# A change to a kernel

A Trainium2 kernel in raw Bass. Each change is traced through the code before it is run; then its result is given, and at the end why.

## The inputs

The reference program's inputs, by name, type and shape:

~~~text
x: float32 [32, 256, 256]
ctx_2048: float32 [32, 77, 512]
g_xattn: float32 [1]
g_ffn: float32 [1]
L0_xattn_w_qkv: float32 [768, 256]
L0_xattn_w_proj: float32 [256, 256]
L0_xattn_b_proj: float32 [256]
L0_ffn_router_gate: float32 [256, 8]
L0_ffn_gate_w: float32 [8, 256, 1024]
L0_ffn_up_w: float32 [8, 256, 1024]
L0_ffn_down_w: float32 [8, 1024, 256]
~~~

## The kernel

This version passes the check below. Parts that the changes do not touch are left out, as marked.

~~~python
import concourse.bass as bass
from concourse import mybir
from contextlib import ExitStack
F32, F16, BF16, I32, U16 = mybir.dt.float32, mybir.dt.float16, mybir.dt.bfloat16, mybir.dt.int32, mybir.dt.uint16
ALU = mybir.AluOpType
ACT = mybir.ActivationFunctionType
AX = mybir.AxisListType.X
B, N, C, NC = 32, 256, 256, 77
H, D = 16, 16
NK = NC + N
T = B * N
E, I, K = 8, 1024, 2
CAP = int(1.25 * ((T * K + E - 1) // E))
TS = 256
REGION = T + TS
NT = T * K // TS + E - 1
HOLD = 6
BITS, CUTS = 30, 14
ROW = C + 4
WPIECE = 6 * 512
WS = 64.0
EPS = 1e-5
KP = 336
# ... lines 24 to 36 stand in the diff
    if isinstance(b.n, int):
        return sum(max(0, min(B, b.n + k)) for k in steps)
    return b.n * len(USES) + sum(steps)
class At:
    def __init__(self, n, half, par):
        self.n, self.half, self.par = n, half, par
    def shift(self, k):
        return At(self.n + k, self.half + (self.par + k) // 2, (self.par + k) % 2)
    def next(self):
# ... lines 46 to 50 left out
def due(b, h, slot):
    if slot % H != h:
        return None
    n = b.shift(-(slot // H))
    return None if isinstance(n.n, int) and not 0 <= n.n < B else n
def head_due(b, h, lag):
    s = (h - lag) % H
    n = due(b, h, s + lag)
    return n and (n, s)
def place(s):
    return s // 4, s % 4 // 2, s % 2
def settle(eng, waits_over):
    eng.sem_inc(waits_over, 1)
def wait(eng, sem, value):
    if isinstance(value, int) and value <= 0:
        return
    eng.wait_ge(sem, value)
def flamingo_block(nc, x, ctx_kT, ctx, g_xattn, g_ffn, wqkvT, wprojT, b_proj, router_w, gate_w, up_w, down_w, out):
    slots = nc.dram_tensor("slots", [E * REGION + TS, ROW], F32).ap()
    wsplit = nc.dram_tensor("wsplit", [4 * E, 128, WPIECE], F16).ap()
    q_turn = nc.dram_tensor("q_turn", [2, 8, D, 3, 2 * N], F16).ap()
    k_turn = nc.dram_tensor("k_turn", [2, 8, D, 3, 2 * KP], F16).ap()
    max_turn = nc.dram_tensor("max_turn", [2, 4, 2, 2 * N], F16).ap()
    ctx_stack = ExitStack()
    with ctx_stack:
        def sb(name, shape, dt=F32):
            return ctx_stack.enter_context(nc.sbuf_tensor(name, shape, dt))
        def sem(name):
            return ctx_stack.enter_context(nc.semaphore(name))
        bank = [ctx_stack.enter_context(nc.psum_tensor(f"pair{i}", [128, 2, 512], F32)) for i in range(2)]
        self_ps = ctx_stack.enter_context(nc.psum_tensor("self_ps", [128, 512], F32))
        ctx_ps = ctx_stack.enter_context(nc.psum_tensor("ctx_ps", [128, 512], F32))
        o_ps = ctx_stack.enter_context(nc.psum_tensor("o_ps", [128, 512], F32))
        misc = ctx_stack.enter_context(nc.psum_tensor("misc", [128, 512], F32))
        ident = sb("ident", [128, 128])
        tri = sb("tri", [128, 128], F16)
        ones16 = sb("ones16", [128, 128], F16)
        ones32 = sb("ones32", [128, 128])
        same_expert = sb("same_expert", [128, 128])
        iscr = sb("iscr", [128, 512], I32)
        iota8 = sb("iota8", [128, 8])
        region_at = sb("region_at", [128, 8])
        before = sb("before", [128, 8, 8])
        slot_num = sb("slot_num", [128, 2])
        tok_of = sb("tok_of", [128, 2])
        tokTi = sb("tokTi", [128, 512], I32)
# ... lines 97 to 109 stand in the diff
        xr = sb("xr", [128, 2, 2, 256])
        stats = sb("stats", [128, 2, 6])
        mv1 = sb("mv1", [128, 2, 2])
        mv2 = sb("mv2", [128, 2, 2])
        ve1 = sb("ve1", [128, 2])
        ve2 = sb("ve2", [128, 2])
        rs1 = sb("rs1", [128, 2])
        rs2 = sb("rs2", [128, 2])
        rden = sb("rden", [128, 16])
        row = sb("row", [128, 2, 2, ROW])
# ... lines 120 to 132 left out
        sel = sb("sel", [128, 2, 8], F16)
        seen = sb("seen", [128, 8], F16)
# ... lines 135 to 165 left out
        count = sb("count", [128, 1])
# ... lines 167 to 172 left out
        ckraw = sb("ckraw", [128, 2, 2, NC])
        xn = sb("xn", [128, 2, 256])
        xT = sb("xT", [128, 512])
        xTh = sb("xTh", [128, 2, 256], F16)
        xTl = sb("xTl", [128, 2, 256], F16)
        qf = sb("qf", [128, 512])
        kf = sb("kf", [128, 512])
        qs = sb("qs", [128, 2, 2, N], F16)
        ks = sb("ks", [128, 2, 2, KP], F16)
        negall = sb("negall", [128, 32])
        negs = sb("negs", [8, 2, 128], F16)
# ... lines 184 to 187 left out
        oTh = sb("oTh", [128, 2, 256], F16)
        oTl = sb("oTl", [128, 2, 256], F16)
        wst = sb("wst", [128, 2, 3, 512])
        wout = sb("wout", [128, 2, 6, 512], F16)
        wb0 = sb("wb0", [128, 4, WPIECE], F16)
        with ExitStack() as att_stack:
            def att(name, shape, dt=F32):
                return att_stack.enter_context(nc.sbuf_tensor(name, shape, dt))
            qst = att("qst", [128, 2, 4, 2, N], F16)
            kst = att("kst", [128, 2, 4, 2, KP], F16)
            p = att("p", [128, 8, 3, N])
        wb1 = sb("wb1", [128, 4, WPIECE], F16)
        wb = (wb0, wb1)
        xe = sb("xe", [128, 2, 2, ROW])
        eTh = sb("eTh", [128, 2, 2, TS], F16)
        eTl = sb("eTl", [128, 2, 2, TS], F16)
        sg = sb("sg", [128, 2, TS])
        h32 = sb("h32", [128, 2, TS])
        hh = sb("hh", [128, 4, TS], F16)
        hl = sb("hl", [128, 4, TS], F16)
# ... lines 208 to 222 left out
        s_const = sem("const_loaded")
        s_made = sem("const_made")
# ... lines 225 to 233 left out
        q_saved, k_saved = sem("q_saved"), sem("k_saved")
        q_stacked = [sem("q_stacked0"), sem("q_stacked1")]
        k_stacked = [sem("k_stacked0"), sem("k_stacked1")]
        max_saved = [sem("max_saved0"), sem("max_saved1")]
        max_in = [sem("max_rows_in0"), sem("max_rows_in1")]
# ... lines 239 to 250 left out
        scored, maxed = sem("scored"), sem("maxed")
        self_scored, ctx_scored, self_exp, ctx_exp = sem("self_scored"), sem("ctx_scored"), sem("self_exp"), sem("ctx_exp")
# ... lines 253 to 267 left out
        def v_view(par, k0, k1, rows=128):
            return va[0:rows, par, k0:k1, 0:H * (D + 1)].rearrange("p k (h d) -> p k h d", h=H)
        def head_rows(hp, n):
            return slice(64 * hp, 64 * hp + n)
# ... lines 272 to 283 left out
            def wait(self):
                self.eng.wait_ge(self.s, self.base + self.n)
            def rest(self):
                self.base, self.n = self.base + self.n, 0
        def batches(eng, body, chain=None):
            def part(n):
# ... lines 290 to 292 left out
            for n in range(-3, 5):
                part(n)
# ... lines 295 to 308 left out
            for n in range(B - 3, B + 3):
                part(n)
        def tiles(eng, body, chain=None):
            def part(*a):
# ... lines 313 to 315 left out
            for n in range(-1, HOLD + 1):
                part(at(n))
# ... lines 318 to 330 left out
            part(at(NT))
        block = ctx_stack.enter_context(nc.Block())
        @block.sync
        def _(sp):
# ... lines 335 to 340 left out
            def load_ctx_values(b):
                wait(sp, pv_done, 4 * (b.n - 1))
                sp.dma_start(v_view(b.par, 2, 3, NC)[:, 0, :, 0:D], ctx[bass.ds(b.n, 1), :, C:].rearrange("a k (h d) -> (a k) h d", h=H)
                             ).then_inc(s_cv[b.par], 16)
            def load_weights(b):
                e, q = b.n // 4, b.n % 4
                wait(sp, w_split, 3 * (b.n - 1))
                for k, w in enumerate((gate_w, up_w)):
# ... lines 349 to 358 left out
            def save_q(b):
                to = q_turn[b.par].rearrange("h d m n -> (h d) m n")
                sp.wait_ge(q_split, b.n + 1)
                sp.dma_start(to[:, 0:3:2], qs[:, 0].rearrange("p c n -> p (c n)").unsqueeze(1).to_broadcast([128, 2, 2 * N])
                             ).then_inc(q_saved, 16)
                sp.dma_start(to[:, 1], qs[:, 1].rearrange("p c n -> p (c n)")).then_inc(q_saved, 16)
            def save_k(b):
                to = k_turn[b.par].rearrange("h d m n -> (h d) m n")
                sp.wait_ge(k_split, b.n + 1)
                sp.wait_ge(ck_split, b.n + 1)
                settle(sp, sp_waits_over)
                sp.dma_start(to[:, 0:2], ks[:, 0].rearrange("p c n -> p (c n)").unsqueeze(1).to_broadcast([128, 2, 2 * KP])
                             ).then_inc(k_saved, 16)
# ... lines 372 to 378 stand in the diff
                    sp.dma_start(stacks[head_rows(hp, ROWS), b.par].rearrange("p a c n -> p a (c n)"),
                                 turn_[b.par].rearrange("(a h) d m n -> h (d m) a n", h=2)[hp]).then_inc(stacked[b.par], 16)
            def save_max(b, j):
                sp.wait_ge(emptied, use(b, f"neg{j}") + 1)
                sp.dma_start(max_turn[b.par, j].rearrange("h (r q) -> (h r) q", r=4), negs[:, j % 2]).then_inc(max_saved[j % 2], 16)
            def max_rows(b, j):
                sp.wait_ge(max_saved[j % 2], 32 * b.n + 16 * (j // 2) + 16)
                sp.dma_start(qst[MAXROW:MAXROW + 65:64, b.par, j].rearrange("h c n -> h (c n)"), max_turn[b.par, j]).then_inc(max_in[j % 2], 16)
            def load_residual(b):
                wait(sp, s_xst[b.par], 16 * b.half)
                wait(sp, row_ready, b.n - 1)
                sp.dma_start(xr[:, b.par], x[bass.ds(b.n, 1)].rearrange("a (t p) c -> p (a t) c", p=128)).then_inc(s_xr[b.par], 16)
            def store_x1(b):
                sp.wait_ge(emptied, use(b, "proj") + 1)
                sp.dma_start(out[bass.ds(b.n * N, N)].rearrange("(t p) c -> p t c", p=128), xr[:, b.par]).then_inc(s_xst[b.par], 16)
            sp.dma_start(wraw[:], wqkvT.rearrange("(k p) n -> p k n", p=128)).then_inc(s_const, 16)
            for a in range(4):
# ... lines 396 to 423 stand in the diff
                    if n := due(b, h, 5):
# ... lines 425 to 431 stand in the diff
            sp.dma_start(out[T:T + TS].rearrange("(s p) c -> p s c", p=128), padrow[:, :, 0:C]).then_inc(s_dummy, 16)
            sp.dma_start(slots[E * REGION:].rearrange("(s p) c -> p s c", p=128), padrow[:]).then_inc(s_dummy, 16)
            sp.wait_ge(s_dummy, 32)
            for par in (0, 1):
                sp.wait_ge(s_wst[par], 16 * B // 2)
                sp.wait_ge(s_xst[par], 16 * B // 2)
            sp.dma_start(wb[0][:], wsplit[0:4].rearrange("q p c -> p q c")).then_inc(s_guess, 16)
            sp.wait_ge(s_padi, 1)
# ... lines 440 to 476 left out
        def _(pool):
# ... lines 478 to 482 left out
                                     pattern=[[-1, 128]], channel_multiplier=1))
            chain(pool.affine_select(out=tri[:], in_=tri[:], compare_op=ALU.is_gt, fill=0.0, base=0,
                                     pattern=[[1, 128]], channel_multiplier=-1))
            chain(pool.memset(ones16[:], 1.0))
            chain(pool.memset(ones32[:], 1.0))
            chain(pool.memset(mhalf[:], -0.5))
            chain(pool.memset(seen[:], 0.0))
            chain(pool.memset(va[:], 1.0))
# ... lines 491 to 496 stand in the diff
            chain(pool.iota(iscr[:, 0:1], [[0, 1]], base=0, channel_multiplier=1))
            chain(pool.iota(iscr[:, 1:9], [[1, 8]], base=0, channel_multiplier=0))
            chain(pool.iota(iscr[:, 16:16 + NT + 1], [[1, NT + 1]], base=0, channel_multiplier=0))
            chain(pool.iota(iscr[:, 128:256], [[-1, 128]], base=128, channel_multiplier=1))
            chain(pool.iota(tokTi[:], [[16 * 128, 4], [1, 128]], base=0, channel_multiplier=0))
            pool.memset(padrow[:], 0.0).then_inc(s_pmade, 1)
            def scatter(b, c, t):
                if (c, t) == (0, 0):
                    pool.wait_ge(idx_ready, b.n + 1)
                    settle(pool, pool_waits_over)
                pool.indirect_dma_start(out=slots[:], out_offset=bass.IndirectOffsetOnAxis(ap=idx[:, b.par, c, t:t + 1], axis=0),
                                        in_=row[:, b.par, t], in_offset=None).then_inc(s_scat[b.par], 16)
            def split(high, low, src, made, done, count):
                pool.tensor_copy(high, src).then_inc(made, 1)
                pool.wait_ge(made, count)
                pool.tensor_tensor(low, src, high, ALU.subtract).then_inc(done, 1)
            def split_x(b):
                pool.wait_ge(emptied, use(b, "x") + 1)
                if not (isinstance(b.n, int) and b.n == 0):
                    pool.wait_ge(filled, use(b.prev(), "v") + 1)
                settle(pool, pool_waits_over)
                split(xTh[:].rearrange("p k t -> p (k t)"), xTl[:].rearrange("p k t -> p (k t)"), xT[:], x_high, x_split, b.n + 1)
            def split_q(b):
                pool.wait_ge(emptied, use(b, "q") + 1)
                wait(pool, q_saved, 32 * b.n)
                settle(pool, pool_waits_over)
                split(qs[:, 0].rearrange("p c n -> p (c n)"), qs[:, 1].rearrange("p c n -> p (c n)"), qf[:], q_high, q_split, b.n + 1)
            def split_k(b):
# ... lines 525 to 528 left out
                split(ks[:, 0, :, 0:N], ks[:, 1, :, 0:N], src, k_high, k_split, b.n + 1)
            def split_ctx_k(b):
                pool.wait_ge(s_ck[b.par], 16 * (b.half + 1))
                wait(pool, k_saved, 32 * b.n)
                settle(pool, pool_waits_over)
                split(ks[:, 0, :, N:NK], ks[:, 1, :, N:NK], ckraw[:, b.par], ck_high, ck_split, b.n + 1)
            def split_o(b):
                pool.wait_ge(emptied, use(b, "o") + 1)
                if not (isinstance(b.n, int) and b.n == 0):
                    pool.wait_ge(filled, use(b.prev(), "proj") + 1)
                settle(pool, pool_waits_over)
                split(oTh[:].rearrange("p k t -> p (k t)"), oTl[:].rearrange("p k t -> p (k t)"), oT[:], o_high, o_split, b.n + 1)
            def scale_weights(b, n):
                if n == 0:
                    pool.wait_ge(s_w[b.par], 48 * (b.half + 1))
                    settle(pool, pool_waits_over)
                pool.tensor_scalar(wst[:, b.par, n], wst[:, b.par, n], WS, None, ALU.mult).then_inc(w_scaled, 1)
            def low_weights(b, n):
                pool.wait_ge(w_high, 3 * b.n + n + 1)
# ... lines 548 to 566 stand in the diff
                    for k in range(3):
                        if n := due(b, h, W_SCALE[k]):
                            scale_weights(n, k)
                        if n := due(b, h, W_LOW[k]):
                            low_weights(n, k)
                    for k in range(4):
                        if n := due(b, h, SCATTER[k]):
                            scatter(n, k // 2, k % 2)
            batches(pool, body)
# ... lines 576 to 585 left out
            for n in range(HOLD):
                pool.wait_ge(held_scaled, n + 1)
                wait(pool, s_add, 32 * n)
                for s in (0, 1):
                    pool.indirect_dma_start(out=out[:], out_offset=bass.IndirectOffsetOnAxis(ap=toki_h[:, n, s:s + 1], axis=0),
                                            in_=held[:, n, s], in_offset=None, compute_op=ALU.add).then_inc(s_add, 16)
            add_tile(at(HOLD))
            with pool.Fori(HOLD // 2, (NT - 1) // 2) as i:
                for j in (1, 2):
# ... lines 595 to 601 stand in the diff
                act.wait_ge(filled, use(b, name) + 1)
                src = misc[0:rows, 0:cols]
                last = act.copy(dst, src) if scale is None else act.mul(dst, src, scale)
                last.then_inc(emptied, 1)
            def body(b):
                for h in range(H):
                    if bh := head_due(b, h, 0):
                        n, s = bh
                        g = n.n * H + s
                        act.wait_ge(self_scored, g + 1)
                        wait(act, pv_done, 4 * n.n + s // 4 - 1)
                        act.activation(p[:, s % 8, 0:2].rearrange("p k q -> p (k q)"), self_ps[:], ACT.Exp).then_inc(self_exp, 1)
                    if n := due(b, h, USES["x"] + 1):
                        wait(act, x_split, n.n)
                        take(n, "x", xT[:])
                    if n := due(b, h, USES["q"] + 1):
                        wait(act, q_split, n.n)
                        take(n, "q", qf[:])
                    if n := due(b, h, USES["k"] + 1):
                        wait(act, k_split, n.n)
                        take(n, "k", kf[:])
                    if n := due(b, h, USES["v"] + 1):
                        act.wait_ge(filled, use(n, "v") + 1)
                        wait(act, pv_done, 4 * (n.n - 1))
                        act.copy(v_view(n.par, 0, 2)[:, :, :, 0:D], misc[:].rearrange("p (t h d) -> p t h d", t=2, h=H)).then_inc(emptied, 1)
                    for j in range(4):
                        if n := due(b, h, USES[f"neg{j}"] + 1):
# ... lines 629 to 632 left out
                            take(n, f"neg{j}", negs[:, j % 2], rows=8, cols=128, scale=1.0 / MSCALE)
                    for g, slot in enumerate(OT_SLOT):
                        if n := due(b, h, slot):
                            act.wait_ge(pv_done, 4 * n.n + 2 * g + 2)
                            if g:
                                act.wait_ge(filled, use(n, "back0") + 1)
                            elif not (isinstance(n.n, int) and n.n == 0):
                                act.wait_ge(filled, use(n.prev(), "back1") + 1)
                            act.copy(oTs[:], o_ps[:]).then_inc(ot_out, 1)
                    if n := due(b, h, USES["o"] + 1):
                        wait(act, o_split, n.n)
                        take(n, "o", oT[:])
                    if n := due(b, h, USES["row"] + 1):
                        take(n, "row", xn2T[:].rearrange("p k t -> p (k t)"))
                    if n := due(b, h, USES["router"] + 2):
                        act.wait_ge(emptied, use(n, "router") + 1)
                        act.activation(ex[:], lg[:], ACT.Exp).then_inc(ex_ready, 1)
                    for k in range(3):
                        if n := due(b, h, W_HIGH[k]):
                            act.wait_ge(w_scaled, 3 * n.n + k + 1)
# ... lines 653 to 663 stand in the diff
                act.copy(eTh[:, t.par].rearrange("p k t -> p (k t)"), misc[:]).then_inc(et_hi, 1)
            def high(t, c):
                u = t.n * 8 + c
                act.wait_ge(mult_done, u + 1)
                act.copy(hh[:, c % 4], h32[:, c % 2]).then_inc(hhi_done, 1)
            def tile(t):
                first = isinstance(t.n, int) and t.n < 0
                last = isinstance(t.n, int) and t.n == NT
                if first:
                    return turned_high(t.next())
                for c in range(8):
                    if not last:
# ... lines 676 to 678 left out
                        act.activation(sg[:, c % 2], bank[c % 4 // 2][:, c % 2, 0:TS], ACT.Silu, scale=1.0 / WS).then_inc(silu_done, 1)
# ... lines 680 to 687 left out
        def _(pe):
            def mm(out_, l, r, start, stop, **kw):
                return pe.matmul(out_, l, r, start=start, stop=stop, **kw)
            def three(dst, lh, ll, rh, rl):
                for n, (l, r) in enumerate(((lh, rh), (ll, rh), (lh, rl))):
                    for k in (0, 1):
                        last = mm(dst, l(k), r(k), n == 0 and k == 0, n == 2 and k == 1)
                return last
            def turn(src, width=128):
                for k in (0, 1):
                    for t in (0, 1):
# ... lines 699 to 728 stand in the diff
            def values(b, a, k):
                last_head = b.n * H + 4 * a + 3
                if k == 0:
                    pe.wait_ge(self_exp, last_head + 1)
                    wait(pe, ot_out, 2 * b.n + a // 2)
# ... lines 734 to 740 stand in the diff
                for j in range(4):
                    at_ = ((j // 2) * 8 + a * 2 + j % 2) * (D + 1)
                    last = mm(o_ps[32 * j:32 * j + 32, (a % 2) * N:(a % 2) * N + N], va[0:n, b.par, k, at_:at_ + 32],
                              p[0:n, (4 * a + j) % 8, k], k == 0, k == 2)
                if k == 2:
                    last.then_inc(pv_done, 1)
            def step(b, name):
                wait(pe, emptied, use(b, name))
                if name == "x":
# ... lines 750 to 766 left out
                elif name.startswith("back"):
                    pe.wait_ge(ot_out, 2 * b.n + int(name[4]) + 1)
                    for t in (0, 1):
                        for u in (0, 1):
                            last = pe.transpose(misc[:, (t * 2 + u) * 128:(t * 2 + u) * 128 + 128],
                                                oTs[:, u * N + t * 128:u * N + t * 128 + 128], ident[:])
                elif name == "o":
                    last = turn(lambda t, c: o[:, t, c * 128:c * 128 + 128])
                elif name == "proj":
                    pe.wait_ge(o_split, b.n + 1)
                    for t in (0, 1):
                        dst = misc[:, t * 256:t * 256 + 256]
# ... lines 779 to 786 stand in the diff
                elif name == "router":
                    for t in (0, 1):
                        for c in (0, 1):
                            last = mm(misc[:, t * 8:t * 8 + 8], xn2T[:, c, t * 128:t * 128 + 128], rout[:, c, :], c == 0, c == 1)
                else:
                    pe.wait_ge(sel_ready, b.n + 1)
                    mm(misc[:, 0:8], tri[:], sel[:, 0], True, False)
                    mm(misc[:, 0:8], ones16[:], seen[:], False, True)
                    mm(misc[:, 8:16], tri[:], sel[:, 1], True, False)
                    mm(misc[:, 8:16], ones16[:], seen[:], False, False)
                    last = mm(misc[:, 8:16], ones16[:], sel[:, 0], False, True)
                last.then_inc(filled, 1)
            pe.wait_ge(s_made, 1)
# ... lines 800 to 809 stand in the diff
                                values(n, a, k)
                    for name, slot in USES.items():
                        if n := due(b, h, slot):
                            if name.startswith("neg"):
                                wait(pe, emptied, use(n, name))
                                turn_max(n, int(name[3]))
                            else:
                                step(n, name)
            batches(pe, body)
            pe.wait_ge(s_cnt_in, 1)
            mm(misc[:, 0:8], ones16[:], seen[:], True, True).then_inc(s_cnt, 1)
# ... lines 821 to 824 left out
            def search(u):
                if u <= BITS + CUTS:
                    pe.wait_ge(s_cnt_in, u + 2)
                    mm(self_ps[:, 0:1], same_expert[:], count[:], True, True).then_inc(s_count, 1)
                elif u == BITS + CUTS + 1:
                    pe.wait_ge(s_limin, 1)
                    mm(self_ps[:, 8:24], ones32[0:8, :], diag[:].rearrange("p a e -> p (a e)"), True, True).then_inc(s_lim, 1)
            def turn_tile(t):
                pe.wait_ge(s_xe[t.par], 16 * (t.half + 1))
                wait(pe, et_lo, t.n)
                turn(lambda s, c: xe[:, t.par, s, c * 128:c * 128 + 128]).then_inc(et_filled, 1)
            def weights(t, part, low, c, k=0):
                off = (low * 3 + part) * 512
                if part < 2:
# ... lines 839 to 842 left out
            def gate_up(t, c):
                u = t.n * 8 + c
                wait(pe, mult_done, u - 3)
                for part in (0, 1):
                    last = three(bank[c % 4 // 2][:, c % 2, part * TS:part * TS + TS],
                                 lambda k: weights(t, part, 0, c, k), lambda k: weights(t, part, 1, c, k),
                                 lambda k: eTh[:, t.par, k, :], lambda k: eTl[:, t.par, k, :])
                last.then_inc(gu_filled, 1)
            y_ps = (ctx_ps, o_ps)
            def down(t, c):
# ... lines 853 to 857 left out
                for s in (0, 1):
                    rows = slice(s * 128, s * 128 + 128)
                    dst = y_ps[t.par][:, s * 256:s * 256 + 256]
                    mm(dst, hh[:, c % 4, rows], weights(t, 2, 0, c), c == 0 and s == 0, False, skip_group_check=True)
                    mm(dst, hl[:, c % 4, rows], weights(t, 2, 0, c), False, False, skip_group_check=True)
                    last = mm(dst, hh[:, c % 4, rows], weights(t, 2, 1, c), False, c == 7, skip_group_check=True)
                if c == 7:
                    last.then_inc(y_filled, 1)
            def tile(t):
# ... lines 867 to 873 left out
                for c in range(8):
                    if not last:
                        if c == 0:
                            pe.wait_ge(et_lo, t.n + 1)
                            pe.wait_ge(s_wl[t.par], 16 * (t.half + 1))
# ... lines 879 to 891 left out
        def _(dve):
# ... lines 893 to 898 left out
            link(dve.tensor_scalar(iscr[:, 11:12], iscr[:, 0:1], 3, None, ALU.logical_shift_right))
            link(dve.tensor_copy(candf[:], iscr[:, 11:12]))
            link(dve.tensor_scalar(candf[:], candf[:], 128.0, None, ALU.mult))
            link(dve.tensor_copy(tokT[:], tokTi[:]))
            link(dve.tensor_scalar(tokT[:], tokT[:], candf[:, 0:1], None, ALU.add))
            link(dve.tensor_copy(iota8[:], iscr[:, 1:9]))
            link(dve.tensor_copy(tnum[:], iscr[:, 16:16 + NT + 1]))
            link(dve.tensor_scalar(iscr[:, 256:384], iscr[:, 128:256], 7, None, ALU.bitwise_and))
# ... lines 907 to 919 stand in the diff
            def norm_stats(step, src, mv, ve, ready):
                if step == 0:
                    for t in (0, 1):
                        settle(dve, dve_waits_over)
                        link.note(dve.bn_stats(stats[:, t], src[:, t]))
                    return
                link.wait()
                settle(dve, dve_waits_over)
                if step == 1:
# ... lines 929 to 932 left out
            def row_max(b, s):
                g = b.n * H + s
                a, c, hp = place(s)
                at_ = a * 8 + hp * 4 + c * 2
                dve.wait_ge(scored, g + 1)
                dve.tensor_reduce(negall[:, at_:at_ + 2], bank[s % 2][:, :, 0:NK], AX, ALU.max, negate=True).then_inc(maxed, 1)
            def o_evac(b, g, step):
# ... lines 940 to 945 left out
                dst = o[:, :, g * 128:g * 128 + 128].rearrange("p t (v d) -> p t v d", d=16)
                dve.tensor_tensor(dst, src[:, :, :, 0:16], bc(rden[:].rearrange("p (t v) -> p t v", t=2), 3, [128, 2, 8, 16]),
# ... lines 948 to 950 left out
            def route(b, step):
                par = b.par
                link.wait()
                if step == 0:
                    dve.tensor_tensor(lg[:], logits, bc(lmax[:], 2, [128, 2, 8]), ALU.subtract).then_inc(emptied, 1)
# ... lines 956 to 982 left out
                elif step == 11:
                    link.note(dve.scalar_tensor_tensor(den[:], pg[:, 0], 1e-9, pg[:, 1], ALU.add, ALU.add))
                    link.note(dve.tensor_reduce(row[:, par, :, C + 3:C + 4].rearrange("p t a -> p (t a)"), ohe[:], AX, ALU.add))
                    link.note(dve.tensor_copy(row[:, par, :, C], tok_of[:]))
                elif step == 12:
                    link.note(dve.reciprocal(den[:], den[:]))
                    link.note(dve.tensor_scalar(tok_of[:], tok_of[:], float(N), None, ALU.add))
                elif step == 13:
                    link.note(dve.tensor_tensor(row[:, par, :, C + 1:C + 3].rearrange("p t c -> p c t"), pg[:],
                                                bc(den[:], 1, [128, 2, 2]), ALU.mult))
                    link.note(dve.tensor_tensor(gall[:, bass.ds(2 * b.n, 2)], ohs[:], bc(den[:], 2, [128, 2, 8]), ALU.mult))
                elif step == 14:
                    dve.wait_ge(filled, use(b, "count") + 1)
                    dve.tensor_tensor(pos[:], logits, bc(region_at[:], 1, [128, 2, 8]), ALU.add).then_inc(emptied, 1)
                    link.note(dve.tensor_tensor(seen[:], seen[:], sel[:, 0], ALU.add))
                elif step == 15:
                    dve.wait_ge(emptied, use(b, "count") + 1)
                    link.note(dve.tensor_tensor(seen[:], seen[:], sel[:, 1], ALU.add))
                    for c in (0, 1):
                        link.note(dve.tensor_tensor(ohq[:, c], oh[:, c], pos[:], ALU.mult))
                elif step == 16:
# ... lines 1004 to 1019 stand in the diff
                    last.then_inc(xn_ready, 1)
# ... lines 1021 to 1043 stand in the diff
                    if quarter == part and (n := due(b, h, slot)):
                        for step in steps:
                            route(n, step)
            def body(b):
                for h in range(H):
                    for quarter in range(4):
                        between(b, h, quarter)
                        if quarter == 0 and (bs := head_due(b, h, M_LAG)):
                            row_max(*bs)
# ... lines 1053 to 1068 left out
            link(dve.tensor_tensor(tbase[:], tnum[:], tbase[:], ALU.subtract))
# ... lines 1070 to 1087 left out
            def counted(compare, src, limit):
                dve.tensor_scalar(gcmp[:], src, limit, 0.0, compare, ALU.add, accum_out=count[:]).then_inc(s_cnt_in, 1)
            def search(u, part):
                if not 0 <= u < 8 * HOLD:
                    return
                if part:
# ... lines 1094 to 1096 left out
                if 0 < u <= BITS and part == 0:
                    link.note(dve.tensor_scalar(keep_i[:], self_ps[:, 0:1], float(CAP), -1.0, ALU.is_ge, ALU.mult))
                elif 0 < u <= BITS and part == 1:
                    link.note(dve.tensor_tensor(keep_i[:], keep_i[:], bit[:], ALU.bitwise_and))
                elif 0 < u <= BITS and part == 2:
                    link.note(dve.tensor_tensor(thr[:], thr[:], keep_i[:], ALU.bitwise_or))
                    link.note(dve.tensor_scalar(bit[:], bit[:], 1, None, ALU.logical_shift_right))
                elif u < BITS and part == 3:
                    link.note(dve.tensor_tensor(cand[:], thr[:], bit[:], ALU.bitwise_or))
                elif u < BITS and part == 4:
                    counted(ALU.is_ge, gT[:], cand[:, 0:1].bitcast(F32))
                elif u == BITS and part == 4:
                    counted(ALU.is_gt, gT[:], thrf)
                elif u == BITS + 1 and part == 0:
                    link.note(dve.tensor_scalar(need[:], self_ps[:, 0:1], -1.0, float(CAP), ALU.mult, ALU.add))
                    link.note(dve.tensor_scalar(gcmp[:], gT[:], thrf, float(4 * T), ALU.not_equal, ALU.mult))
                elif u == BITS + 1 and part == 1:
                    link.note(dve.tensor_tensor(tokT[:], tokT[:], gcmp[:], ALU.add))
                elif BITS + 1 < u <= BITS + CUTS + 1 and part == 0:
                    link.note(dve.tensor_scalar(candf[:], self_ps[:, 0:1], need[:, 0:1], stepf[:, 0:1], ALU.is_le, ALU.mult))
                elif BITS + 1 < u <= BITS + CUTS + 1 and part == 1:
                    link.note(dve.tensor_tensor(cut[:], cut[:], candf[:], ALU.add))
                    link.note(dve.tensor_scalar(stepf[:], stepf[:], 0.5, None, ALU.mult))
                elif BITS < u <= BITS + CUTS and part == 3:
                    link.note(dve.tensor_tensor(candf[:], cut[:], stepf[:], ALU.add))
                elif BITS < u <= BITS + CUTS and part == 4:
                    counted(ALU.is_lt, tokT[:], candf[:, 0:1])
                elif u == BITS + CUTS + 1 and part == 3:
                    link.note(dve.tensor_scalar(diag[:, 0], ident[0:8, 0:8], thr[0:8, 0:1].bitcast(F32), None, ALU.mult))
                    dve.tensor_scalar(diag[:, 1], ident[0:8, 0:8], cut[0:8, 0:1], None, ALU.mult).then_inc(s_limin, 1)
                elif u == BITS + CUTS + 2 and part == 0:
# ... lines 1128 to 1130 left out
                elif (u, part) in ((BITS + CUTS + 2, 1), (BITS + CUTS + 3, 1)):
                    link.note(dve.tensor_tensor(tcmp2[:], tcmp[:], bc(lim[:, u - BITS - CUTS - 2], 1, shape), ALU.mult))
                elif (u, part) in ((BITS + CUTS + 2, 2), (BITS + CUTS + 3, 2)):
                    dst = (thr_t, cut_t)[u - BITS - CUTS - 2]
                    link.note(dve.tensor_reduce(dst[:], tcmp2[:], AX, ALU.add))
            def turned_low(t):
                dve.wait_ge(et_hi, t.n + 1)
                dve.tensor_tensor(eTl[:, t.par].rearrange("p k t -> p (k t)"), misc[:], eTh[:, t.par].rearrange("p k t -> p (k t)"),
                                  ALU.subtract).then_inc(et_lo, 1)
            def low_h(t, c):
                dve.wait_ge(hhi_done, t.n * 8 + c + 1)
                dve.tensor_tensor(hl[:, c % 4], h32[:, c % 2], hh[:, c % 4], ALU.subtract).then_inc(hlo_done, 1)
# ... lines 1143 to 1147 left out
            y_ps = (ctx_ps, o_ps)
# ... lines 1149 to 1200 left out
            def tile(t):
# ... lines 1202 to 1207 left out
                for c in range(8):
                    if not last:
# ... lines 1210 to 1212 left out
                        dve.tensor_tensor(h32[:, c % 2], sg[:, c % 2], bank[c % 4 // 2][:, c % 2, TS:2 * TS], ALU.mult).then_inc(mult_done, 1)
# ... lines 1214 to 1246 left out
def kernel(x, ctx_2048, g_xattn, g_ffn, L0_xattn_w_qkv, L0_xattn_w_proj, L0_xattn_b_proj,
# ... lines 1248 to 1252 left out
    kT = ctx[:, :, :C].reshape(B, NC, 2, 128).transpose(0, 3, 2, 1)
    arrays = {
        "x": np.asarray(x), "ctx_kT": kT, "ctx": ctx, "g_xattn": np.asarray(g_xattn), "g_ffn": np.asarray(g_ffn),
        "wqkvT": np.asarray(L0_xattn_w_qkv).T, "wprojT": np.asarray(L0_xattn_w_proj).T, "b_proj": np.asarray(L0_xattn_b_proj),
# ... lines 1257 to 1265 left out
    return r.results[0]["out"][:T].reshape(B, N, C)
~~~

## The check

Each version is built for the chip and then run in the instruction-level simulator with its race detector on. The run must end, and the outputs must be finite and agree with the reference within bounds. A version can fail by a data race, a semaphore race, a deadlock, NaN or inf, wrong values, a read of memory that it has not written, or a refusal by the build. The simulator fills memory that was never written with NaN and refuses most reads of bytes that still belong to an earlier tile.

## Change 1, to the kernel above

~~~diff
--- before.py
+++ after.py
@@ -24,13 +24,13 @@
 ROWS = 3 * D
 MAXROW = ROWS
 MSCALE = 64.0
-USES = {"x": -28, "q": -24, "k": -21, "v": -14, "neg0": -7, "neg1": -3, "neg2": 1, "neg3": 5,
-        "back0": 12, "back1": 19, "o": 22, "proj": 26, "row": 32, "router": 39, "count": 47}
-S_LAG, M_LAG, T_LAG = -12, -11, -1
-V_SLOT, OT_SLOT = (4, 8, 12, 16), (11, 19)
+USES = {"x": -30, "q": -25, "k": -22, "v": -15, "neg0": -8, "neg1": -4, "neg2": 0, "neg3": 4,
+        "back0": 11, "back1": 19, "o": 22, "proj": 25, "row": 30, "router": 37, "count": 45}
+S_LAG, M_LAG, T_LAG = -13, -12, -2
+V_SLOT, OT_SLOT = (3, 7, 11, 15), (11, 19)
 VROW = H * (D + 1) + D
 W_SCALE, W_HIGH, W_LOW = (0, 2, 3), (7, 8, 13), (10, 12, 14)
-SCATTER = (51, 53, 55, 57)
+SCATTER = (49, 51, 53, 55)
 def use(b, name):
     t = USES[name]
     steps = [-((o - t) // 16) for o in USES.values()]
@@ -97,13 +97,13 @@
         mhalf = sb("mhalf", [128, 2])
         wraw = sb("wraw", [128, 2, 768])
         praw = sb("praw", [128, 2, 256])
-        braw = sb("braw", [1, 256])
+        braw = sb("braw", [33, 256])
         rout = sb("rout", [128, 2, 8])
         wq = sb("wq", [128, 2, 2, 256], F16)
         wk = sb("wk", [128, 2, 2, 256], F16)
         wv = sb("wv", [128, 2, 2, 256], F16)
         wp = sb("wp", [128, 2, 2, 256], F16)
-        bp = sb("bp", [1, 2, 256], F16)
+        bp = sb("bp", [128, 256], F16)
         tgx = sb("tgx", [128, 1])
         tgf = sb("tgf", [128, 1])
         xb = sb("xb", [128, 2, 2, 256])
@@ -372,7 +372,7 @@
                 sp.dma_start(to[:, 2], ks[:, 1].rearrange("p c n -> p (c n)")).then_inc(k_saved, 16)
             def stack(b, stacks, turn_, saved, stacked):
                 wait(sp, self_scored, H * (b.n - 1))
-                wait(sp, ctx_scored, H * (b.n - 1))
+                wait(sp, ctx_scored, H // 2 * (b.n - 1))
                 settle(sp, sp_waits_over)
                 sp.wait_ge(saved, 32 * (b.n + 1))
                 for hp in (0, 1):
@@ -396,28 +396,29 @@
                 for c in (0, 1):
                     r = (a % 2) * 64 + c * 32
                     sp.dma_start(praw[r:r + 32, a // 2], wprojT[c * 128 + a * 32:c * 128 + a * 32 + 32]).then_inc(s_const, 16)
-            sp.dma_start(braw[:], b_proj.rearrange("(a n) -> a n", a=1)).then_inc(s_const, 16)
+            for r in (0, 32):
+                sp.dma_start(braw[r:r + 1], b_proj.rearrange("(a n) -> a n", a=1)).then_inc(s_const, 16)
             sp.dma_start(rout[:], router_w.rearrange("(k p) n -> p k n", p=128)).then_inc(s_const, 16)
             sp.dma_start(tgx[:], g_xattn.rearrange("(a n) -> a n", a=1).to_broadcast([128, 1])).then_inc(s_const, 16)
             sp.dma_start(tgf[:], g_ffn.rearrange("(a n) -> a n", a=1).to_broadcast([128, 1])).then_inc(s_const, 16)
             def body(b):
                 for h in range(H):
                     for j in range(4):
-                        if n := due(b, h, 4 * j - 3):
+                        if n := due(b, h, 4 * j - 4):
                             max_rows(n, j)
-                        if n := due(b, h, 4 * j - 5):
+                        if n := due(b, h, 4 * j - 6):
                             save_max(n, j)
-                    if n := due(b, h, -38):
+                    if n := due(b, h, -40):
                         load_x(n)
-                    if n := due(b, h, -21):
+                    if n := due(b, h, -22):
                         save_q(n)
-                    if n := due(b, h, -19):
+                    if n := due(b, h, -20):
                         save_k(n)
+                    if n := due(b, h, -18):
+                        stack(n, qst, q_turn, q_saved, q_stacked)
                     if n := due(b, h, -17):
-                        stack(n, qst, q_turn, q_saved, q_stacked)
-                    if n := due(b, h, -16):
                         stack(n, kst, k_turn, k_saved, k_stacked)
-                    if n := due(b, h, -14):
+                    if n := due(b, h, -15):
                         load_ctx_values(n)
                     if n := due(b, h, -6):
                         load_weights(n)
@@ -425,7 +426,7 @@
                         load_residual(n)
                     if n := due(b, h, 16):
                         store_weights(n)
-                    if n := due(b, h, 28):
+                    if n := due(b, h, 27):
                         store_x1(n)
             batches(sp, body)
             sp.wait_ge(s_padrow, 1)
@@ -491,6 +492,7 @@
             for hp in (0, 1):
                 chain(pool.memset(kst[64 * hp + 32:64 * hp + 64], MSCALE))
             chain(pool.memset(ks[:], 0.0))
+            chain(pool.memset(bp[:], 0.0))
             chain(pool.memset(before[:], 1.0))
             chain(pool.affine_select(out=before[:], in_=before[:], compare_op=ALU.is_gt, fill=0.0, base=0,
                                      pattern=[[1, 8], [-1, 8]], channel_multiplier=0))
@@ -548,19 +550,19 @@
                 pool.tensor_tensor(wout[:, b.par, 3 + n], wst[:, b.par, n], wout[:, b.par, n], ALU.subtract).then_inc(w_split, 1)
             def body(b):
                 for h in range(H):
-                    if n := due(b, h, -31):
+                    if n := due(b, h, -33):
                         pool.wait_ge(ve1_ready, n.n + 1)
                         pool.tensor_tensor(rs1[:], ve1[:], mhalf[:], ALU.pow).then_inc(rs1_ready, 1)
-                    if n := due(b, h, 28):
+                    if n := due(b, h, 27):
                         pool.wait_ge(ve2_ready, n.n + 1)
                         pool.tensor_tensor(rs2[:], ve2[:], mhalf[:], ALU.pow).then_inc(rs2_ready, 1)
+                    if n := due(b, h, -29):
+                        split_x(n)
                     if n := due(b, h, -27):
-                        split_x(n)
-                    if n := due(b, h, -25):
                         split_ctx_k(n)
-                    if n := due(b, h, -23):
+                    if n := due(b, h, -24):
                         split_q(n)
-                    if n := due(b, h, -20):
+                    if n := due(b, h, -21):
                         split_k(n)
                     if n := due(b, h, USES["o"] + 1):
                         split_o(n)
@@ -595,7 +597,7 @@
                     add_tile(At(2 * i + j, i + j // 2, j % 2))
         @block.scalar
         def _(act):
-            act.wait_ge(s_const, 208)
+            act.wait_ge(s_const, 224)
             act.activation(tgx[:], tgx[:], ACT.Tanh).then_inc(s_tanh, 1)
             act.activation(tgf[:], tgf[:], ACT.Tanh).then_inc(s_tanh, 1)
             def take(b, name, dst, rows=128, cols=512, scale=None):
@@ -653,11 +655,10 @@
                             if k == 0:
                                 wait(act, s_wst[n.par], 16 * n.half)
                             act.copy(wout[:, n.par, k], wst[:, n.par, k]).then_inc(w_high, 1)
-                    if bh := head_due(b, h, 0):
+                    if (bh := head_due(b, h, 0)) and h % 2:
                         n, s = bh
-                        g = n.n * H + s
-                        act.wait_ge(ctx_scored, g + 1)
-                        act.activation(p[0:NC, s % 8, 2], ctx_ps[0:NC, 0:N], ACT.Exp).then_inc(ctx_exp, 1)
+                        act.wait_ge(ctx_scored, n.n * H // 2 + s // 2 + 1)
+                        act.activation(p[0:NC, s % 8 - 1:s % 8 + 1, 2], ctx_ps[0:NC].rearrange("p (h q) -> p h q", h=2), ACT.Exp).then_inc(ctx_exp, 1)
             batches(act, body)
             def turned_high(t):
                 act.wait_ge(et_filled, t.n + 1)
@@ -699,30 +700,37 @@
                         last = pe.transpose(misc[:, k * 256 + t * 128:k * 256 + t * 128 + 128],
                                             src(t, k), ident[:])
                 return last
-            def scores(b, s):
+            def score_half(b, s, t):
                 g = b.n * H + s
                 a, c, hp = place(s)
                 rows = head_rows(hp, ROWS)
-                wait(pe, maxed, g - 1)
-                if s == 0:
-                    pe.wait_ge(q_stacked[b.par], 32 * (b.half + 1))
-                    pe.wait_ge(k_stacked[b.par], 32 * (b.half + 1))
-                for t in (0, 1):
-                    last = mm(bank[s % 2][:, t, 0:NK], qst[rows, b.par, a, c, t * 128:t * 128 + 128],
-                              kst[rows, b.par, a, c, 0:NK], True, True)
-                last.then_inc(scored, 1)
-            def turned_scores(b, s):
-                g = b.n * H + s
+                if t == 0:
+                    wait(pe, maxed, g - 1)
+                    if s == 0:
+                        pe.wait_ge(q_stacked[b.par], 32 * (b.half + 1))
+                        pe.wait_ge(k_stacked[b.par], 32 * (b.half + 1))
+                last = mm(bank[s % 2][:, t, 0:NK], qst[rows, b.par, a, c, t * 128:t * 128 + 128],
+                          kst[rows, b.par, a, c, 0:NK], True, True)
+                if t == 1:
+                    last.then_inc(scored, 1)
+            def turned_self(b, s, k):
                 a, c, hp = place(s)
                 rows = head_rows(hp, ROWS + 1)
-                if s % 4 == 0:
-                    pe.wait_ge(max_in[a % 2], 32 * b.n + 16 * (a // 2) + 16)
-                wait(pe, self_exp, g)
-                for k in (0, 1):
-                    last = mm(self_ps[:, k * N:k * N + N], kst[rows, b.par, a, c, k * 128:k * 128 + 128], qst[rows, b.par, a, c], True, True)
-                last.then_inc(self_scored, 1)
-                wait(pe, ctx_exp, g)
-                mm(ctx_ps[0:NC, 0:N], kst[rows, b.par, a, c, N:NK], qst[rows, b.par, a, c], True, True).then_inc(ctx_scored, 1)
+                if k == 0:
+                    if s % 4 == 0:
+                        pe.wait_ge(max_in[a % 2], 32 * b.n + 16 * (a // 2) + 16)
+                    wait(pe, self_exp, b.n * H + s)
+                last = mm(self_ps[:, k * N:k * N + N], kst[rows, b.par, a, c, k * 128:k * 128 + 128], qst[rows, b.par, a, c], True, True)
+                if k == 1:
+                    last.then_inc(self_scored, 1)
+            def turned_ctx(b, s):
+                a, c, hp = place(s)
+                rows = head_rows(hp, ROWS + 1)
+                if s % 2 == 0:
+                    wait(pe, ctx_exp, b.n * H // 2 + s // 2)
+                last = mm(ctx_ps[0:NC, s % 2 * N:s % 2 * N + N], kst[rows, b.par, a, c, N:NK], qst[rows, b.par, a, c], True, True)
+                if s % 2:
+                    last.then_inc(ctx_scored, 1)
             def turn_max(b, j):
                 pe.wait_ge(maxed, b.n * H + 4 * j + 4)
                 mm(misc[0:8, 0:128], negall[:, 8 * j:8 * j + 8], ident[:], True, True).then_inc(filled, 1)
@@ -734,7 +742,7 @@
                     if a == 0:
                         pe.wait_ge(emptied, use(b, "v") + 1)
                 if k == 2:
-                    pe.wait_ge(ctx_exp, last_head + 1)
+                    pe.wait_ge(ctx_exp, b.n * H // 2 + 2 * a + 2)
                     if a == 0:
                         pe.wait_ge(s_cv[b.par], 16 * (b.half + 1))
                 n = 128 if k < 2 else NC
@@ -779,8 +787,7 @@
                         for n, (l, s) in enumerate(((oTh, 0), (oTl, 0), (oTh, 1))):
                             for c in (0, 1):
                                 mm(dst, l[:, c, t * 128:t * 128 + 128], wp[:, s, c, :], n == 0 and c == 0, False)
-                        mm(dst, ones16[0:1, :], bp[:, 0, :], False, False)
-                        last = mm(dst, ones16[0:1, :], bp[:, 1, :], False, True)
+                        last = mm(dst, ones16[:], bp[:], False, True)
                 elif name == "row":
                     pe.wait_ge(row_ready, b.n + 1)
                     last = turn(lambda t, c: row[:, b.par, t, c * 128:c * 128 + 128])
@@ -800,10 +807,15 @@
             pe.wait_ge(s_pmade, 2)
             def body(b):
                 for h in range(H):
-                    if bs := head_due(b, h, S_LAG):
-                        scores(*bs)
-                    if bs := head_due(b, h, T_LAG):
-                        turned_scores(*bs)
+                    if (bs := head_due(b, h, 0)) and h % 2 == 0:
+                        turned_ctx(bs[0], bs[1])
+                    for k in (0, 1):
+                        if bs := head_due(b, h, S_LAG):
+                            score_half(*bs, k)
+                        if bs := head_due(b, h, T_LAG):
+                            turned_self(*bs, k)
+                    if (bs := head_due(b, h, 0)) and h % 2 == 0:
+                        turned_ctx(bs[0], bs[1] + 1)
                     for a, slot in enumerate(V_SLOT):
                         for k in range(3):
                             if n := due(b, h, slot + k):
@@ -907,13 +919,14 @@
             link(dve.tensor_scalar(same_expert[:], iscr[:, 256:384], 0.0, None, ALU.is_equal))
             link(dve.tensor_scalar(region_at[:], iota8[:], float(REGION), None, ALU.mult))
             dve.tensor_scalar(padrow[:, :, C], slot_num[:], float(T), None, ALU.add).then_inc(s_padrow, 1)
-            dve.wait_ge(s_const, 208)
+            dve.wait_ge(s_const, 224)
             link(dve.tensor_scalar(wraw[:, :, 0:256], wraw[:, :, 0:256], D ** -0.5, None, ALU.mult))
             for w, src in ((wq, wraw[:, :, 0:256]), (wk, wraw[:, :, 256:512]), (wv, wraw[:, :, 512:768]), (wp, praw[:])):
                 link(dve.tensor_copy(w[:, 0], src))
                 link(dve.tensor_tensor(w[:, 1], src, w[:, 0], ALU.subtract))
-            link(dve.tensor_copy(bp[:, 0], braw[:]))
-            dve.tensor_tensor(bp[:, 1], braw[:], bp[:, 0], ALU.subtract).then_inc(s_made, 1)
+            for r in (0, 32):
+                link(dve.tensor_copy(bp[r:r + 1], braw[r:r + 1]))
+            dve.tensor_tensor(bp[32:33], braw[32:33], bp[32:33], ALU.subtract).then_inc(s_made, 1)
             dve.wait_ge(s_tanh, 2)
             link(dve.tensor_scalar(bitf[:], tgf[:], 1.0 / (WS * WS), None, ALU.mult))
             link(dve.tensor_copy(tgf[:], bitf[:]))
@@ -1004,16 +1017,16 @@
                     link.note(dve.tensor_reduce(idxf[:], ohq[:], AX, ALU.add))
                 else:
                     dve.tensor_copy(idx[:, par], idxf[:]).then_inc(idx_ready, 1)
-            ROUTE = {(40, 2): (0,), (41, 2): (1,), (41, 3): (2,), (42, 0): (3,), (42, 1): (4,), (42, 2): (5,), (42, 3): (6, 7),
-                     (43, 0): (8,), (43, 1): (9,), (43, 2): (10,), (43, 3): (11,), (44, 0): (12,), (44, 1): (13,),
-                     (48, 3): (14,), (49, 0): (15,), (49, 1): (16,), (49, 2): (17,)}
+            ROUTE = {(38, 2): (0,), (39, 2): (1,), (39, 3): (2,), (40, 0): (3,), (40, 1): (4,), (40, 2): (5,), (40, 3): (6, 7),
+                     (41, 0): (8,), (41, 1): (9,), (41, 2): (10,), (41, 3): (11,), (42, 0): (12,), (42, 1): (13,),
+                     (46, 3): (14,), (47, 0): (15,), (47, 1): (16,), (47, 2): (17,)}
             def between(b, h, quarter):
-                for step, (slot, part) in enumerate(((-32, 0), (-32, 2), (-32, 3))):
+                for step, (slot, part) in enumerate(((-34, 0), (-34, 2), (-34, 3))):
                     if quarter == part and (n := due(b, h, slot)):
                         if step == 0:
                             dve.wait_ge(s_x[n.par], 16 * (n.half + 1))
                         norm_stats(step, xb[:, n.par], mv1, ve1, ve1_ready)
-                if quarter == 2 and (n := due(b, h, -30)):
+                if quarter == 2 and (n := due(b, h, -32)):
                     dve.wait_ge(rs1_ready, n.n + 1)
                     for t in (0, 1):
                         last = dve.tensor_scalar(xn[:, t], xb[:, n.par, t], mv1[:, t, 0:1], rs1[:, t:t + 1], ALU.subtract, ALU.mult)
@@ -1021,23 +1034,23 @@
                 for g, slot in enumerate((USES["back0"] + 1, USES["back1"] + 1)):
                     if quarter < 2 and (n := due(b, h, slot)):
                         o_evac(n, g, quarter)
-                if quarter == 0 and (n := due(b, h, 27)):
+                if quarter == 0 and (n := due(b, h, USES["proj"] + 1)):
                     dve.wait_ge(filled, use(n, "proj") + 1)
                     dve.wait_ge(s_xr[n.par], 16 * (n.half + 1))
                     xrow = xr[:, n.par].rearrange("p t c -> p (t c)")
                     dve.scalar_tensor_tensor(xrow, misc[:], tgx[:, 0:1], xrow, ALU.mult, ALU.add).then_inc(emptied, 1)
-                for step, (slot, part) in enumerate(((27, 2), (28, 0), (28, 2))):
+                for step, (slot, part) in enumerate(((26, 2), (27, 0), (27, 2))):
                     if quarter == part and (n := due(b, h, slot)):
                         if step == 0:
                             dve.wait_ge(emptied, use(n, "proj") + 1)
                         norm_stats(step, xr[:, n.par], mv2, ve2, ve2_ready)
-                if quarter == 2 and (n := due(b, h, 29)):
+                if quarter == 2 and (n := due(b, h, 28)):
                     dve.wait_ge(rs2_ready, n.n + 1)
                     wait(dve, s_scat[n.par], 64 * n.half)
                     for t in (0, 1):
                         last = dve.tensor_scalar(row[:, n.par, t, 0:C], xr[:, n.par, t], mv2[:, t, 0:1], rs2[:, t:t + 1], ALU.subtract, ALU.mult)
                     last.then_inc(row_ready, 1)
-                if quarter == 0 and (n := due(b, h, 40)):
+                if quarter == 0 and (n := due(b, h, USES["router"] + 1)):
                     dve.wait_ge(filled, use(n, "router") + 1)
                     link.note(dve.tensor_reduce(lmax[:], logits, AX, ALU.max))
                 for (slot, part), steps in ROUTE.items():
~~~

### Trace

1. Hunks in order.
- `USES`, `S_LAG`, `M_LAG`, `T_LAG`, `V_SLOT`, `SCATTER`: new slots for the `misc` uses (`back1` and `o` keep theirs) and the head stages.
- `braw` grows to [33,256]; `bp` goes from [1,2,256] to [128,256] F16.
- `stack`: the `ctx_scored` wait becomes 8 per batch.
- SP: two `braw` loads; new slots for saves, stacks, max rows and loads.
- Pool: `memset(bp)`; moved splits and powers.
- ACT: `s_const` 224; one context exp per head pair, over all 512 columns of `ctx_ps`.
- PE: `scores`/`turned_scores` become `score_half`, `turned_self`, `turned_ctx`; `values` waits on the pair count; one bias matmul.
- DVE: `s_const` 224, `bp` rows 0 and 32, shifted ROUTE, norm and row slots.

2. Constants. Loads on `s_const`: wraw 1, praw 8, braw 2, rout, tgx, tgf: 14·16 = 224. This agrees with both waits; the old 13·16 = 208 did too.

3. Bias. Row 0 gets the high half; row 32 gets a high copy, then `braw - bp`, the low half. All other rows are zero, so `ones16[:]` against `bp[:]` sums high + low, with K=128, M=128, N=256. Starts 0 and 32 are legal quadrants and both inputs share one. Rows 1..31 of `braw` are unwritten but unread. Does the Pool memset race the DVE writes? It precedes the `iscr` iotas in `chain`, and DVE consumes those iotas and then writes `padrow`, before it touches `bp`. The DVE wait itself lies in omitted lines; any wait that covers the iotas through that chain covers the memset. PE waits `s_made` and `s_pmade`. SBUF use shrinks by 512 bytes.

4. Is `use()` still a valid ticket? It counts strictly earlier slots, so residues mod 16 must differ. They are x 2, q 7, k 10, v 1, neg 8, 12, 0, 4, back 11, 3, o 6, proj 9, row 14, router 5, count 13. All are distinct. Earliest slot -40 floors to -3 and latest 55 to 3, within `range(-3, 5)` and up to B+2. In the loop the span 45-(-30)=75 gives a step of at most 5; count handles batch b-2, at most 26, so 31 stays below B.

5. PE against ACT. `turned_self` of head s now runs at PE slot s-2 and waits `self_exp` 16n+s, meaning head s-1, issued at the start of ACT slot s-1. So PE slot τ needs ACT slots up to τ finished. Can ACT slot τ need PE slot τ? Self exp τ needs PE slot τ-2. All `take` calls sit at USES+1, hence PE τ-1. The pair exp at odd τ needs the second `turned_ctx`, PE slot τ-1. OT at 11 needs group 1, finished at 7+2=9; OT at 19 needs group 3, finished at 17. Router exp at 39 needs DVE (38,2), which needs PE 37. No cycle. Self exp at s=8 waits `pv_done` 4n+1, finished at PE slot 5, also earlier.

6. PE back uses: `back0` at 11 needs the OT copy in ACT slot 11, whose inputs end at PE 9. `back1` at 19 needs ACT 19 likewise. `values` a=0 at slot 3 waits `ot_out` 2n, ACT slot 19 of the previous batch, residue 3, whose inputs end at 17. Closed.

7. Context pair counts. First trip, n=0, s=0: the wait is 0 and skipped; halves 0:256 and 256:512 are written, `ctx_scored` 1. ACT at s=1 waits 1 and writes `p[0:77, 0:2, 2]`; both sides are [77,2,256]. At s=2 PE waits `ctx_exp` 1. At n=5, s=7 ACT waits 5·8+3+1=44, the 44th pair. Last: n=31, s=15 waits 248+7+1=256, the total. `values` k=2, a=3 waits 8n+8, supplied by ACT slot 15 before PE slot 17. The slice `s % 8 - 1` is 0 at least because s is odd. The symbolic `//` resembles `b.n // 4` in `load_weights`.

8. Overwrites of `p`: the pair lies in one group of four, and the self exp of odd s earlier on ACT already waited for group s//4-2. Closed by `wait(act, pv_done, ...)`.

9. `stack` of b waits `self_scored` 16(b-1) and `ctx_scored` 8(b-1), all of batches up to b-2. The last such pair is at PE slot 14-32=-18, the same slot as the q stack. Does PE slot 14 wait on later SP work? It needs `max_in` for head 0, SP slot -4, residue 12, earlier. No loop. `load_ctx_values` at -15 needs group 3 at 17-32=-15; PE there needs nothing from SP at or after it.

10. Max rows. neg0 filled -8, evacuated -7, saved -6, loaded -4, read from -2. Head 4j+3 is reduced at 4j-9, before neg j at 4j-8. Could j=2 increments satisfy the j=0 wait on `max_in[0]`? neg2 is filled at PE slot 0, after head 0 waited at -2. Next batch's neg0 at 8 follows head 8's wait at 6. For `max_in[1]`: 4 after 2, 12 after 10. The context reads one or two slots later see the same rows, and the next writer of them passes `stack` first.

11. Other chains. `split_x` -29 follows the previous v at -31; the next `split_x`, -13, follows v at -15. q: evac and split -24, save -22; k: evac and split -21, save -20. `split_ctx_k` at -27 needs the previous save at -36. proj evac 26, norm (26,2) to (27,2), pow 27, row at 28, row turn 30. `stats` is used at residues 14 and 10–11, never interleaved. Router, route, count and scatter all move by -2 together.

12. PSUM. The second start in `ctx_ps` clears bits, not data, and nothing accumulates there, as with the two halves of `self_ps`. The Trainium skill warns that different row tiles must not write one bank at the same time. Heads s and s+1 use rows 0:49 and 64:113, same quadrants, and no semaphore now separates them. At slot 4, `turned_self` of head 6, also rows 0:49, stands twice between them; matmuls start in order, so the second context matmul cannot overlap the first. At batch 31, slot 14, neither `score_half` nor `turned_self` is due, so heads 14 and 15 run back to back. That is a true exposure on silicon. Whether the race detector models row tiles within PE is not shown; PE program order otherwise orders the writes, and the columns are disjoint.

13. Interleaving score and self halves: each `scored` or `self_scored` increment sits on the second half, and matmuls complete in order. Different banks are targeted.

14. Unseen waits on `ctx_exp` or `ctx_scored` after the batches, if any, cannot be judged.

15. Weighing: semaphore totals, tickets and slots are all consistent, with no cycle. The riskiest new access is the second half of `ctx_ps` written from the other row tile. For ordinary slots in-order PE starts behind `turned_self` close it; at the final pair only queue order does. The forecast is a pass, with a PSUM conflict report as the main alternative.

Verdict before the run: it passes the check (chance of passing: 77 in 100).

### Result

The version failed with a data race.

~~~text
PsumBankConflict: PSUM bank conflict (core 0): PE WRITE(ctx_ps) and the earlier PE WRITE(ctx_ps) both use PSUM bank 5, partitions 0-31, and nothing orders them: the earlier instruction is PE instruction #101 and engine PE is only synchronized with PE instructions through #100. PSUM collision: two Tensor Engine matmuls from different row tiles (stationary operands at SBUF partitions 0 and 64, tiling mode 64x128) write the same PSUM bank quadrant (partitions 0-76 and 0-76) without ordering. The PE array runs different row tiles of one tiling mode concurrently; on trn2 this is NRT error 1004 (PSUM_COLLISION) at 4 or more fp32 columns per matmul and silently wrong sums at 1-2 columns.
Prior Instruction I-3752 :  PE Matmult out=[dt.float32@ctx_ps_set:[[512, 77], [1, 256]]] in=[dt.float16@qst_set:[[4096, 49], [1, 256]], dt.float16@kst_set+256:[[5376, 49], [1, 77]]] start_tensor_calc=True stop_tensor_calc=True tile_size=(64, 128) tile_position=(0, 0) 
Current Instruction I-3759 :  PE Matmult out=[dt.float32@ctx_ps_set+256:[[512, 77], [1, 256]]] in=[dt.float16@qst_set+262144:[[4096, 49], [1, 256]], dt.float16@kst_set+344320:[[5376, 49], [1, 77]]] start_tensor_calc=True stop_tensor_calc=True tile_size=(64, 128) tile_position=(64, 0)  update:S[ctx_scored]++1
~~~

## Trying a fix

Step 12 names this pair, but the message shows heads 0 and 1, positions (0, 0) and (64, 0), colliding on `ctx_ps` at slot 0 despite `turned_self` between. Queue order never suffices; the odd matmul needs a completion wait on the even one, so both must increment `ctx_scored`.

~~~diff
--- before.py
+++ after.py
@@ -373,5 +373,5 @@
             def stack(b, stacks, turn_, saved, stacked):
                 wait(sp, self_scored, H * (b.n - 1))
-                wait(sp, ctx_scored, H // 2 * (b.n - 1))
+                wait(sp, ctx_scored, H * (b.n - 1))
                 settle(sp, sp_waits_over)
                 sp.wait_ge(saved, 32 * (b.n + 1))
@@ -658,5 +658,5 @@
                     if (bh := head_due(b, h, 0)) and h % 2:
                         n, s = bh
-                        act.wait_ge(ctx_scored, n.n * H // 2 + s // 2 + 1)
+                        act.wait_ge(ctx_scored, n.n * H + s + 1)
                         act.activation(p[0:NC, s % 8 - 1:s % 8 + 1, 2], ctx_ps[0:NC].rearrange("p (h q) -> p h q", h=2), ACT.Exp).then_inc(ctx_exp, 1)
             batches(act, body)
@@ -729,7 +729,7 @@
                 if s % 2 == 0:
                     wait(pe, ctx_exp, b.n * H // 2 + s // 2)
-                last = mm(ctx_ps[0:NC, s % 2 * N:s % 2 * N + N], kst[rows, b.par, a, c, N:NK], qst[rows, b.par, a, c], True, True)
-                if s % 2:
-                    last.then_inc(ctx_scored, 1)
+                else:
+                    pe.wait_ge(ctx_scored, b.n * H + s)
+                mm(ctx_ps[0:NC, s % 2 * N:s % 2 * N + N], kst[rows, b.par, a, c, N:NK], qst[rows, b.par, a, c], True, True).then_inc(ctx_scored, 1)
             def turn_max(b, j):
                 pe.wait_ge(maxed, b.n * H + 4 * j + 4)
~~~

For odd s, PE waits for 16n + s, exactly the even head's increment, so the second write follows the first. ACT waits for both, and the next pair still waits on `ctx_exp`. The count is again 16 per batch, matched in `stack`. The wait depends only on an earlier PE matmul, so it adds no cycle. The main risk is a later fault in the moved slots, which the early stop hid. Chance of passing: 80 in 100.

The patched version passed the check.

The run confirms that the wait removes the collision and that no other fault appears; no chip ran it. This cures the fault and keeps the paired exp, but gives up any overlap of the pair's two matmuls. "Queue order never suffices" is too wide: it orders matmuls of one row tile. "both must increment `ctx_scored`" is also too strong, since a separate semaphore for even heads would serve. The printed code shows no other such place.

## Why change 1 failed

The deciding rule is on the Trainium skill's PSUM page: different row tiles may not access one bank at the same time, and software must synchronize them. Before the change, `wait(pe, ctx_exp, g)` made PE wait until ACT had read the previous head.

A chip is exposed too: 256 columns is in the range for error 1004 (not run). Whether slot 0 really overlaps behind its four intervening matmuls is unsettled.

The trace in hindsight. Step 12 found the hazard, then closed the ordinary slots with "matmuls start in order, so the second context matmul cannot overlap the first". Ordered starts and ends are not a wait on completion. The Trainium skill's tensor engine page shows matmuls on different row tiles starting about 4 ns apart. The intervening `turned_self` may delay the second matmul, but that is timing and not synchronization.

The same step called heads 14 and 15 of batch 31 "a true exposure on silicon". Step 15 repeated the false closure of the ordinary slots and still let "only queue order" carry a pass.

The printed lines showed it: `head_rows` gives starts 0 and 64, `s % 2 * N` keeps both halves in one bank, and the diff removes `wait(pe, ctx_exp, g)`. A stated rule broken at a known pair should have outweighed doubt about the detector. The counts in steps 2, 4, 7 and 9 hold on a recount for the failing version; the patched version returns `ctx_scored` to 16 per batch.

To carry over. When a change lets two matmuls share a PSUM bank under one wait, compare the start partitions of their stationary operands. If the row tiles differ within one tiling mode and the output quadrants overlap, require an explicit drain between them or a wait that covers the first one's completion, on its own increment or on one ordered after it, whatever the columns or the matmuls between.
